# A change to a kernel

A Trainium2 kernel in raw Bass for eight cores. Each change is traced through the code before it is run; then its result is given, and at the end why.

## The inputs

From the reference program:

~~~python
kernel_name = 'mk_adaln_d2_jaxref_r8_2eeb36'
~~~

The reference program's inputs, by name, type and shape, before any split over the cores:

~~~text
L0_attn_x: float32 [16, 512, 128]
L0_attn_Wq: float32 [128, 512]
L0_attn_Wk: float32 [128, 512]
L0_attn_Wv: float32 [128, 512]
L0_attn_Wout: float32 [512, 128]
L0_attn_bout: float32 [128]
L0_ffn_w_gate: float32 [128, 8]
L0_ffn_w_expert: float32 [128, 128]
L0_ffn_b_expert: float32 [128]
L0_c: float32 [16, 128]
L0_wmod: float32 [128, 768]
L1_attn_Wq: float32 [128, 128]
L1_attn_Wk: float32 [128, 128]
L1_attn_Wv: float32 [128, 128]
L1_attn_bias_table: float32 [255, 16]
L1_attn_ln_gamma: float32 [128]
L1_attn_ln_beta: float32 [128]
L1_ffn_w_router: float32 [128, 8]
L1_ffn_w_gating: float32 [128, 8]
L1_ffn_w_gate: float32 [8, 128, 512]
L1_ffn_w_up: float32 [8, 128, 512]
L1_ffn_w_down: float32 [8, 512, 128]
L1_c: float32 [16, 128]
L1_wmod: float32 [128, 768]
~~~

## The kernel

This version passes the check below. Parts that the changes do not touch are left out, as marked.

~~~python
import numpy as np
import concourse.bass as bass
from concourse import mybir
from concourse.alu_op_type import AluOpType as ALU
from contextlib import ExitStack
F32 = mybir.dt.float32
F32R = mybir.dt.float32r
I32 = mybir.dt.int32
ACT = mybir.ActivationFunctionType
X = mybir.AxisListType.X
CORES = 8
BATCHES, S, D = 16, 512, 128
OWN = BATCHES // CORES
# ... lines 14 to 16 left out
P = 128
NC = S // P
# ... lines 19 to 29 left out
E1, FF = 8, 512
FC = FF // P
TEMP = 0.1
NH = 3
NU = 3
NF = E1 * FC
WARM = 11
LATE1 = ((), (0,), (1, 2), (3,), (4, 5), (6,), (7,), ())
def path_steps(total):
    first, last = total - OWN, total - 1
    steps, mixture = [], []
    def add(k, *s):
        steps.append((k, s))
# ... lines 43 to 65 left out
    def mix():
        if any(s[0] == "gu" for _, s in mixture):
            steps.append(mixture.pop(0))
            if mixture[0][1][0] == "down":
                steps.append(mixture.pop(0))
    for s in (("load",), ("init", 0), ("ln", 0), ("lnb", 0), ("init", 1), ("ht", 0), ("scb",),
              ("proj0", 0), ("v0", 0), ("v0", 1), ("gates",), ("xp",)):
# ... lines 73 to 78 left out
    for k in range(total):
        for p in range(PAIRS):
            maxima, turned = ahead(k, p)
            prev = (k, p - 1) if p else (k - 1, PAIRS - 1)
            for jc in range(NC):
# ... lines 84 to 97 left out
                if jc == 1 and 0 < PAIRS * k + p <= E1:
                    add(k, "expert", PAIRS * k + p - 1)
                if jc in (1, 2):
                    n = len(maxima) // 2
                    steps.extend(maxima[n * (jc - 1):n * jc])
                if jc == 3:
                    steps.append(turned)
# ... lines 105 to 109 left out
                if k < last:
# ... lines 111 to 116 left out
    for n, (k, g) in enumerate(groups):
        prev, nxt = groups[n - 1] if n else None, groups[n + 1] if n + 1 < len(groups) else None
        for jc in range(NC):
            for hp in range(2):
                add(k, "sc1", g, jc, hp)
                if n == jc == hp == 0:
                    add(last, "pv0", PAIRS - 1, NC - 1)
# ... lines 124 to 133 left out
                if n == 2 and not hp:
                    after0(last, (2, jc))
                if hp == 1:
                    if n == 0 and jc == 1:
                        add(last, "z0", PAIRS - 1)
                    if n == 0 and jc > 1:
                        add(last, ("zt", "rz0")[jc - 2], PAIRS - 1)
                    if n == 1:
                        after0(last, (1, jc))
                    if n == 2:
                        before1(last, (2, jc))
# ... lines 145 to 154 left out
                    if n == G + 1 and jc < 3:
                        add(first, *(("lnb", 4), ("ht", 3), ("route",))[jc])
                        if jc == 2:
                            mixture = mixture_steps(first)
                if k == last and g:
                    mix()
        if nxt:
            add(nxt[0], "mt1", nxt[1])
        if n + 2 < len(groups):
            add(groups[n + 2][0], "proj1", groups[n + 2][1])
# ... lines 165 to 180 stand in the diff
SIDE = {"gates", "mt0", "z0", "out0", "count", "full", "pos"}
def on_side(k, s, first):
    return s[0] in SIDE or (s[0] == "ht" and s[1] < 2) or (s[0] in ("mt1", "d1") and k == first)
class Batch:
    def __init__(self, path, k):
        self.path, self.k, self.col = path, k, path.cols[k]
        self.prefix, self.first, self.last = path.prefix(k), k == path.counted, k == len(path.cols) - 1
        self.par = k % 2
class Path:
    def __init__(self, cols):
        self.cols, self.counted, self.last = cols, len(cols) - OWN, len(cols) - 1
        self.steps = path_steps(len(cols))
        self.batches = [Batch(self, k) for k in range(len(cols))]
        self.slot, self.before, last, n = {}, {}, [None] * (NU + 1), 0
        for use in self.steps:
            if use[1][0] in UNITS:
                u = NU if on_side(*use, self.counted) else n % NU
                n += u < NU
                self.slot[use], self.before[use], last[u] = u, last[u], use
        self.last_aside = last[NU]
# ... lines 201 to 204 left out
JOINED = SHORT.steps.index((EARLY + 1, ("sc0", 0, 0)))
assert SHORT.steps[:JOINED] == LONG.steps[:JOINED] and (len(LONG.cols) - len(SHORT.cols)) % 6 % 3 == 0
class Signal:
    def __init__(self, sem, per, early, base=0):
        self.sem, self.per, self.early, self.base = sem, per, early, base
    def at(self, path, batch, n=0):
        assert -self.per <= n < self.per
        if n < 0:
            batch, n = batch - 1, n + self.per
        if batch < 0:
            return self.base
        has = self.early if path.prefix(batch) else self.per
        before = sum(self.early if path.prefix(k) else self.per for k in range(batch))
        return self.base + before + min(n + 1, has)
class Chain:
    def __init__(self, sem):
        self.sem, self.n = sem, 0
    def add(self):
        self.n += 1
        return 1
def build_program(nc, x, cT, wmod, wqkv0, wout0, bout0, wg0, we0, be0, wqk1, wv1T, table, t_last,
                  gamma, beta, wr1, wgu1, wd1, counted, out):
    ctx = ExitStack()
    with ctx:
        def sb(name, shape, dt=F32):
            return ctx.enter_context(nc.sbuf_tensor(name, shape, dt))
        def sem(name):
            return ctx.enter_context(nc.semaphore(name))
# ... lines 233 to 235 left out
        wo = sb("wo", [P, PAIRS, D])
        bo = sb("bo", [P, D])
        wg = sb("wg", [P, E0])
        we = sb("we", [P, D])
        be = sb("be", [P, D])
        w1 = sb("w1", [P, 2, 2, G, 3, QR], F32R)
        wv = sb("wv", [P, D])
        biasd = sb("biasd", [P, H1, 2 * P])
        tlast = sb("tlast", [P, H1])
        wr = sb("wr", [P, 2, E1])
        wgu = sb("wgu", [P, E1, 2, FF])
        wd = sb("wd", [P, E1, FC, D])
        wgate = sb("wgate", [P, 2, 2, D])
# ... lines 249 to 256 left out
        gam = sb("gam", [P, D])
        bet = sb("bet", [P, D])
        xin = sb("xin", [P, NC, D])
        gates = sb("gates", [P, 2, 4, D])
# ... lines 261 to 268 left out
        nrm = sb("nrm", [P, NC, D])
        h32 = sb("h32", [P, S])
        hT = sb("hT", [P, 2, S], F32R)
        xres = sb("xres", [P, 2, NC, D])
# ... lines 273 to 280 left out
        att = sb("att", [P, NC, D])
# ... lines 282 to 284 left out
        sm = sb("sm", [P, NC, 2, E1])
        sm2 = sb("sm2", [P, NC, 2, E1])
        sm3 = sb("sm3", [P, NC, E1])
        sc4 = sb("sc4", [P, 8, NC])
        cs = sb("cs", [P, NC, E0])
        oh = sb("oh", [P, NC, E0])
        ks = sb("ks", [P, S], F32R)
        rz1 = sb("rz1", [P, NC, HG])
        fT = sb("fT", [P, 2, S], F32R)
        cw = sb("cw", [P, 2, NC, E1])
# ... lines 295 to 300 stand in the diff
        X1 = [xs[:, i, :] for i in range(2)]
        K1 = [qk[:, i, :, :, :].rearrange("p a b n -> p (a b) n") for i in range(2)]
        OT = [oT[:, 0:2, :].rearrange("p a n -> p (a n)")[:, 0:S + 2 * P],
              oT[:, 2:4, :].rearrange("p a n -> p (a n)")[:, 0:S + 2 * P]]
        pairs_out = [hs[:, 0, :], hs[:, 1, :], oT[:, 2, :], oT[:, 3, :], oT[:, 0, :], oT[:, 1, :]]
        rz0 = th[:, 0, :]
        rzb = th[:, 1, :]
        zt = acc[:, :, :].rearrange("p c d -> p (c d)")
        scb = hs[:, 2, 0:2 * P].rearrange("p (l m) -> p l m", l=2)
        gbo = hs[:, 2, 2 * P:3 * P]
        gbe = hs[:, 2, 3 * P:4 * P]
        half = att
        vt = PS[:, 0, :].rearrange("p (c d) -> p c d", c=NC)
        gbeta = PS[:, 1, 0:D]
        tv = [PS[:, 1, (1 + i) * D:(2 + i) * D] for i in range(2)]
# ... lines 316 to 319 left out
        raw1 = xres[:, 1, 0:2, :]
# ... lines 321 to 323 left out
        t0 = xres[0:H1, 1, 2, 0:1]
        tabx = nc.dram_tensor("tabx", (H1, 384), F32).ap()
        ring = [ctx.enter_context(nc.psum_tensor(f"ring{u}", [P, 2, S], F32)) for u in range(NU)]
        O = ctx.enter_context(nc.psum_tensor("O", [P, S], F32))
        side = ctx.enter_context(nc.psum_tensor("Y", [P, 1, S], F32))
        ring.append(side)
        Y = side[:, 0, :].rearrange("p (c d) -> p c d", c=NC)
# ... lines 331 to 374 left out
        gu_ps = signal("gu_ps", NF, 0)
        down_ps = signal("down_ps", NF, 0)
# ... lines 377 to 392 left out
        wshi_up = signal("wshi_up", 2 * E1, 0)
        th_up = signal("th_up", NF, 0)
# ... lines 395 to 410 left out
        att_up = signal("att_up", G, 0)
        xf_up = signal("xf_up", 1, 0)
        rt_up = signal("rt_up", 1, 0)
        cw_up = signal("cw_up", 1, 0)
        hs_up = signal("hs_up", NF, 0)
        gs_up = signal("gs_up", NF, 0)
# ... lines 417 to 422 stand in the diff
        dve_a = Chain(sem("vector_a"))
        scb_up = signal("scb_up", 1, 1)
        xp_up = signal("xp_up", 1, 1)
        rstd_up = {n: signal(f"rstd_up{n}", 1, int(n < 2)) for n in range(5)}
        ps0_up = signal("ps0_up", 3 * PAIRS, 3 * PAIRS)
# ... lines 428 to 433 left out
        ws_up = signal("ws_up", 2 * E1, 0)
# ... lines 435 to 437 left out
        def freed_by(s):
            k = s[0]
            if k == "gates":
# ... lines 441 to 483 left out
            return gs_up, s[1]
        def run(eng, parts, chains=()):
            def walk(path, steps):
                for k, step in steps:
                    if step[0] in parts:
                        parts[step[0]](path.batches[k], *step[1:])
            walk(SHORT, SHORT.steps[:JOINED])
            counts = [c.n for c in chains]
            eng.wait_ge(flag_up.sem, flag_up.at(SHORT, EARLY - 1))
            with eng.If(eng.value_load(flag[0:1, 0:1], min_val=0, max_val=1) < 1):
                walk(SHORT, SHORT.steps[JOINED:])
            with eng.Else():
                for c, n in zip(chains, counts):
                    c.n = n
                walk(LONG, LONG.steps[JOINED:])
        def unit(ph, *s):
            return ring[ph.path.slot[ph.k, s]]
        def products(ph, e):
            return O[:, :].rearrange("p (c d) -> p c d", c=NC) if e % 2 and (ph.last or e == E1 - 1) else Y
        def turn(ph, n):
            return (n if ph.first else NF + n) % NH
        def pieces(ph, n):
            if n == NF - 2:
                return [] if ph.last else [(ph.path.batches[ph.k + 1], 0)]
# ... lines 508 to 511 left out
        def normed(ph, n):
            return xin[:, :, :] if n == 0 else att[:, :, :] if n == 3 else xres[:, ph.par, :, :]
        block = ctx.enter_context(nc.Block())
        @block.sync
        def _(sp):
# ... lines 517 to 545 left out
            def expert(ph, e):
                sp.dma_start(wgu[:, e, :, :], wgu1[:, e, :, :]).then_inc(s_ffn, 16)
                sp.dma_start(wd[:, e, :, :], wd1[:, e, :, :]).then_inc(s_ffn, 16)
# ... lines 549 to 554 left out
            def down(ph, n):
                if n == NF - 1:
                    for i in range(2):
                        rows = slice(2 * i, 2 * i + 2)
                        sp.wait_ge(fout_up.sem, fout_up.at(ph.path, ph.k, i))
                        sp.dma_start(ov[ph.col - BEFORE][:, rows, :], acc[:, rows, :]).then_inc(stored.sem, 16)
# ... lines 561 to 563 left out
        def _(pool):
# ... lines 565 to 585 left out
            def scb_step(ph):
# ... lines 587 to 589 left out
                pool.tensor_copy(scb, sT[:, :, ph.col:ph.col + 1].broadcast_to([P, 2, P])).then_inc(scb_up.sem, 1)
            def xp(ph):
# ... lines 592 to 596 left out
                pool.tensor_tensor(gbo, gates[:, ph.par, 0, :], bo[:, :], ALU.mult).then_inc(pool_a.sem, pool_a.add())
                pool.wait_ge(pool_a.sem, pool_a.n)
                pool.tensor_tensor(xres[:, ph.par, :, :], xin[:, :, :], gbo.unsqueeze(1).broadcast_to([P, NC, D]),
                                   ALU.add).then_inc(xp_up.sem, 1)
            def ln(ph, n):
# ... lines 602 to 604 left out
                pool.tensor_tensor(shift[:, :], negmean[:, :], rstd[:, :], ALU.mult).then_inc(rstd_up[n].sem, 1)
# ... lines 606 to 616 left out
            def gate0(ph):
                if ph.first:
                    pool.wait_ge(s_small, 160)
                pool.tensor_tensor(gbe, gates[:, ph.par, 1, :], be[:, :], ALU.mult).then_inc(pool_a.sem, pool_a.add())
                pool.wait_ge(pool_a.sem, pool_a.n)
                pool.wait_ge(y0_up.sem, y0_up.at(ph.path, ph.k))
                pool.tensor_tensor(nrm[:, :, :], nrm[:, :, :], gbe.unsqueeze(1).broadcast_to([P, NC, D]), ALU.add
                                   ).then_inc(yb_up.sem, 1)
            def v1(ph):
                t, last = ph.k, ph.path.last
                if ph.first:
                    pool.wait_ge(pv0_ps.sem, pv0_ps.at(ph.path, last, NC * PAIRS - 1))
                    pool.memset(V1[:, :, :, DH1:DH1 + 1], 1.0).then_inc(s_ones, 1)
                    pool.wait_ge(z0_ps.sem, z0_ps.at(ph.path, last, PAIRS - 1))
# ... lines 631 to 633 left out
                pool.tensor_tensor(vt.rearrange("p c (h m) -> p c h m", h=H1), V1[:, :, :, 0:DH1],
                                   tlast[:, :].unsqueeze(1).unsqueeze(3).broadcast_to([P, NC, H1, DH1]),
                                   ALU.mult).then_inc(vt_up.sem, 1)
            def tv_step(ph):
                t, gate = ph.k, gates[:, ph.par, 2, :]
                pool.tensor_tensor(gbeta, gate, bet[:, :], ALU.mult).then_inc(pool_a.sem, pool_a.add())
                pool.wait_ge(pool_a.sem, pool_a.n)
                pool.tensor_tensor(gate, gate, gam[:, :], ALU.mult).then_inc(g1_up.sem, 1)
                pool.wait_ge(nrm_up[2].sem, nrm_up[2].at(ph.path, t))
                pool.tensor_tensor(xres[:, ph.par, :, :], xres[:, ph.par, :, :],
                                   gbeta.unsqueeze(1).broadcast_to([P, NC, D]), ALU.add
                                   ).then_inc(xb_up.sem, 1)
            def proj1(ph, g):
                t = ph.k
                pool.wait_ge(lo1_up.sem, lo1_up.at(ph.path, t, 2 * g + 1))
                pool.wait_ge(s_rows, 3)
                for h in range(HG):
                    pool.tensor_scalar(K1[g % 2][:, h, :], as32(ks[:, :]), mask[:, h:h + 1], 1.0,
                                       ALU.mult, ALU.mult).then_inc(km_up.sem, 1)
# ... lines 653 to 658 stand in the diff
            pool.wait_ge(s_gconst, 22)
            run(pool, {"scb": scb_step, "xp": xp, "ln": ln,
                    "sum0": sum0, "gate0": gate0, "v1": v1,
                       "tv": tv_step, "proj1": proj1, "post1": post1, "gu": gu},
                [pool_a])
        @block.scalar
        def _(act):
            ID, EXP, TANH, COPY = ACT.Identity, ACT.Exp, ACT.Tanh, ACT.Copy
            act.wait_ge(s_c, 16)
            act.activation(cth, craw, TANH, scale=0.5).then_inc(s_th, 1)
            def init(ph, n):
                if n == 0:
                    act.wait_ge(s_const, 1)
                    act.activation(onesr[:, :], ones[:, :], COPY).then_inc(s_ones0, 1)
                if n == 1:
                    act.wait_ge(s_wq, 16)
                    for q in w0_parts:
                        act.activation(w0[:, 0, q], raw0[:, q], COPY).then_inc(s_whi, 1)
            def ht(ph, l):
                t, u, col = ph.k, unit(ph, "ht", l), ph.col
# ... lines 679 to 682 left out
                if l != 1:
                    to = hT if l < 3 else fTs[1 - ph.first]
                    act.activation(to[:, 0, :], u[:, 0, :], ID, bias=b, scale=c).then_inc(hhi_up[l].sem, 1)
                act.activation(h32[:, :], u[:, 0, :], ID, bias=b, scale=c).then_inc(h32_up[l].sem, 1)
            def lnb(ph, n):
                src = normed(ph, n)
                act.wait_ge(rstd_up[n].sem, rstd_up[n].at(ph.path, ph.k))
                for c in range(NC):
                    i = act.activation(nrm[:, c, :], src[:, c, :], ID, bias=shift[:, c:c + 1], scale=rstd[:, c:c + 1])
# ... lines 692 to 694 left out
            def v0(ph, i):
                act.wait_ge(v0_ps.sem, v0_ps.at(ph.path, ph.k, i))
                act.wait_ge(pv0_ps.sem, pv0_ps.at(ph.path, ph.k, -1))
                act.activation(V[:, 2 * i:2 * i + 2, :], unit(ph, "v0", i)[:, :, :], COPY).then_inc(v0_up.sem, 1)
            def proj0(ph, p):
                act.wait_ge(proj0_ps.sem, proj0_ps.at(ph.path, ph.k, p))
                act.activation(qk[:, p % 2, 0, :, :], unit(ph, "proj0", p)[:, :, :], COPY).then_inc(hi0_up.sem, 1)
            def mt0(ph, p):
                act.wait_ge(mt0_ps.sem, mt0_ps.at(ph.path, ph.k, p))
                act.activation(mrow[:, p % 2, :], unit(ph, "mt0", p)[:, 0, :], COPY).then_inc(m0_up.sem, 1)
            def sc0(ph, p, jc):
# ... lines 706 to 711 left out
                act.activation(Pt[:, jc, :, :], unit(ph, "sc0", p, jc)[:, :, :], EXP,
                               scale=SCALE0).then_inc(p0_up.sem, 1)
            def pv0(ph, p, jc):
# ... lines 715 to 720 left out
                act.activation(pairs_out[q % len(pairs_out)], O[:, :], COPY).then_inc(oc0_up.sem, 1)
            def z0(ph, p):
                act.wait_ge(z0_ps.sem, z0_ps.at(ph.path, ph.k, p))
                act.wait_ge(o0_up.sem, o0_up.at(ph.path, ph.k, p - 1))
                act.activation(rz0, unit(ph, "z0", p)[:, 0, :], COPY).then_inc(zc_up.sem, 1)
            def zt_step(ph, p):
                act.wait_ge(rz_up.sem, rz_up.at(ph.path, ph.k, p))
                act.activation(rzb.rearrange("p (b c) -> p b c", c=QR),
                               rzs[:, :].unsqueeze(2).broadcast_to([P, S // QR, QR]), COPY).then_inc(rzb_up.sem, 1)
# ... lines 730 to 732 left out
            def v1(ph):
                act.wait_ge(v1_ps.sem, v1_ps.at(ph.path, ph.k))
                if ph.first:
                    act.wait_ge(pv0_ps.sem, pv0_ps.at(ph.path, ph.path.last, NC * PAIRS - 1))
# ... lines 737 to 740 left out
                u = unit(ph, "v1")
                act.activation(V1[:, :, :, 0:DH1], u[:, 0, :].rearrange("p (c h m) -> p c h m", c=NC, h=H1),
                               COPY).then_inc(v1_up.sem, 1)
            def tv_step(ph):
                act.wait_ge(tv_ps.sem, tv_ps.at(ph.path, ph.k))
                act.activation(tv[1 - ph.first], unit(ph, "tv")[:, 0, 0:D], COPY).then_inc(tv_up.sem, 1)
            def proj1(ph, g):
                t = ph.k
                act.wait_ge(proj1_ps.sem, proj1_ps.at(ph.path, t, g))
                u = unit(ph, "proj1", g)
                act.activation(X1[g % 2][0:96, :], u[0:96, 0, :], COPY).then_inc(hi1_up.sem, 1)
                act.wait_ge(km_up.sem, km_up.at(ph.path, t, HG * g - 1))
                act.activation(ks[0:96, :], u[0:96, 1, :], COPY).then_inc(hi1_up.sem, 1)
            def mt1(ph, g):
                act.wait_ge(mt1_ps.sem, mt1_ps.at(ph.path, ph.k, g))
                act.activation(X1[g % 2][96:100, :], unit(ph, "mt1", g)[0:4, 0, :], COPY).then_inc(m1_up.sem, 1)
            def sc1(ph, g, jc, hp):
# ... lines 758 to 761 left out
                else:
                    act.wait_ge(pv0_ps.sem, pv0_ps.at(ph.path, ph.path.last, NC * (PAIRS - 1) + n))
                    act.wait_ge(ps0_up.sem, ps0_up.at(ph.path, ph.path.last, 3 * PAIRS - 1))
                act.activation(Pt[:, n % 4, :, :], unit(ph, "sc1", g, jc, hp)[:, :, :], EXP,
                               scale=SCALE1).then_inc(p1_up.sem, 1)
            def d1(ph, g):
# ... lines 768 to 771 left out
                act.activation(OT[g % 2][:, 0:S], O[:, :], COPY).then_inc(ot1_up.sem, 1)
                act.wait_ge(d1_ps.sem, d1_ps.at(ph.path, t, g))
                act.activation(OT[g % 2][:, S:S + 2 * P], unit(ph, "d1", g)[:, 0, 2 * P - 1::-1], COPY).then_inc(ot1_up.sem, 1)
            def weights(ph, m):
                if m == 0:
                    act.wait_ge(s_ffn, 32 * E1)
                hi_parts(ph, m)
            def route(ph):
                act.wait_ge(rt_up.sem, rt_up.at(ph.path, ph.k))
                act.activation(sm2[:, :, 0, :], sm[:, :, 0, :], EXP).then_inc(er_up.sem, 1)
                act.activation(sm2[:, :, 1, :], sm[:, :, 1, :], EXP, scale=1.0 / TEMP).then_inc(er_up.sem, 1)
# ... lines 783 to 788 stand in the diff
                if n >= 2 or not ph.first:
                    act.wait_ge(hs_up.sem, hs_up.at(ph.path, f, n - 2))
                act.activation(th[:, n % 2, :], unit(ph, "gu", n)[:, 0, :], TANH, scale=0.5).then_inc(th_up.sem, 1)
                for b, m in pieces(ph, n):
                    hi_parts(b, m)
            def hi_parts(ph, m):
# ... lines 795 to 799 left out
                act.activation(ws[:, i, 0, :, :], wgu[:, e, :, q * 256:(q + 1) * 256], COPY
                               ).then_inc(wshi_up.sem, 1)
            run(act, {"init": init, "weights": weights, "lnb": lnb, "norm1": norm1, "ht": ht, "v0": v0, "proj0": proj0, "mt0": mt0, "sc0": sc0,
                    "pv0": pv0, "z0": z0, "zt": zt_step, "gate0": gate0, "v1": v1,
                      "tv": tv_step, "proj1": proj1, "mt1": mt1, "sc1": sc1, "d1": d1, "route": route, "gu": gu})
        @block.vector
        def _(dve):
            dve.memset(ones[:, :], 1.0).then_inc(s_const, 1)
            dve.memset(as32(xs[96:128, :, :]), 0.0).then_inc(s_rows, 1)
            def init(ph, n):
                if n == 0:
                    dve.wait_ge(s_th, 1)
                    dve.scalar_tensor_tensor(cth, cth, 1.0, craw, ALU.add, ALU.mult).then_inc(s_silu, 1)
                    dve.wait_ge(s_silu, 1)
                    dve.tensor_scalar(sT[:, :, :], cth, 0.5, None, ALU.mult).then_inc(s_silu, 1)
# ... lines 815 to 825 left out
                if n == 3:
                    dve.wait_ge(s_w1, 16)
                    for k in range(2):
                        r = (raw1[:, k, :].rearrange("p (g m) -> p g m", g=G).unsqueeze(2)
                             .broadcast_to([P, G, 3, QR]))
# ... lines 831 to 840 left out
            def gates_step(ph):
                t, n = ph.k, 1 if ph.prefix else 4
                dve.wait_ge(gates_ps.sem, gates_ps.at(ph.path, t))
                gp = unit(ph, "gates")[:, 0, 0:n * D].rearrange("p (k d) -> p k d", k=n)
                g, hv = gates[:, ph.par, 0:n, :], half[:, 0:n, :]
                dve.tensor_scalar(hv, gp, 0.0, 0.5, ALU.is_ge, ALU.subtract).then_inc(A.sem, A.add())
                dve.wait_ge(A.sem, A.n)
                dve.scalar_tensor_tensor(g, hv, 4.0, gp, ALU.mult, ALU.mult).then_inc(A.sem, A.add())
                dve.wait_ge(A.sem, A.n)
                dve.scalar_tensor_tensor(g, g, 0.5, hv, ALU.max, ALU.mult).then_inc(gates_up.sem, 1)
            def ln(ph, n):
# ... lines 852 to 862 left out
                dve.tensor_scalar(negmean[:, :], mv[:, :, 0], -1.0, None, ALU.mult)
# ... lines 864 to 870 left out
            def proj0(ph, p):
                i = p % 2
                dve.wait_ge(hi0_up.sem, hi0_up.at(ph.path, ph.k, p))
                dve.tensor_tensor(qk[:, i, 1, :, :], unit(ph, "proj0", p)[:, :, :], as32(qk[:, i, 0, :, :]),
                                  ALU.subtract).then_inc(lo0_up.sem, 1)
            def max0(ph, p, k):
                t = ph.k
                dve.wait_ge(max0_ps.sem, max0_ps.at(ph.path, t, 4 * p + k))
                dve.tensor_reduce(nm0[:, k, 0:65:64], unit(ph, "max0", p, k)[:, :, :], X,
# ... lines 880 to 887 left out
            def rz0_step(ph, p):
# ... lines 889 to 893 left out
                dve.tensor_tensor(o, o, rz0, ALU.mult).then_inc(o0_up.sem, 1)
            def wide(g):
                return g.unsqueeze(1).broadcast_to([P, NC, D])
            def out0(ph):
                t, xr = ph.k, xres[:, ph.par, :, :]
# ... lines 899 to 901 left out
                dve.tensor_tensor(nrm[:, :, :], y, wide(gates[:, ph.par, 0, :]), ALU.mult).then_inc(ga0_up.sem, 1)
                dve.wait_ge(ga0_up.sem, ga0_up.at(ph.path, t))
                dve.wait_ge(xp_up.sem, xp_up.at(ph.path, t))
                dve.tensor_tensor(xr, xr, nrm[:, :, :], ALU.add).then_inc(A.sem, A.add())
# ... lines 906 to 908 left out
            def gate0(ph):
# ... lines 910 to 920 left out
                dve.tensor_tensor(nrm[:, :, :], y, wide(gates[:, ph.par, 1, :]), ALU.mult).then_inc(y0_up.sem, 1)
# ... lines 922 to 925 left out
            def choose(lg, t):
# ... lines 927 to 930 left out
                dve.scalar_tensor_tensor(sm3[:, :, :], sm[:, :, 0, :], 0.0,
                                         rev[:, :].unsqueeze(1).broadcast_to([P, NC, E0]),
                                         ALU.is_equal, ALU.mult).then_inc(A.sem, A.add())
# ... lines 934 to 938 left out
            def count(ph):
# ... lines 940 to 947 left out
                dve.scalar_tensor_tensor(cs[:, 0, :], cs[:, 1, :], valid[:, ph.col:ph.col + 1], cs[:, 0, :],
                                         ALU.mult, ALU.add).then_inc(counts_up.sem, 1)
            def full(ph):
                dve.wait_ge(full_ps.sem, full_ps.at(ph.path, ph.k))
                dve.tensor_reduce(sc4[:, 0, 0:1], unit(ph, "full")[:, 0, 0:E0], X, ALU.min).then_inc(A.sem, A.add())
                dve.wait_ge(A.sem, A.n)
                dve.scalar_tensor_tensor(flag[:, :], sc4[:, 0, 0:1], float(CAP), valid[:, EARLY:EARLY + 1],
                                         ALU.is_lt, ALU.mult).then_inc(flag_up.sem, 1)
            def pos(ph):
                t, xr = ph.k, xres[:, ph.par, :, :]
                dve.wait_ge(pos_ps.sem, pos_ps.at(ph.path, t))
                ps = unit(ph, "pos")[:, 0, 0:NC * E0].rearrange("p (c e) -> p c e", c=NC)
                dve.scalar_tensor_tensor(sm3[:, :, :], ps, float(CAP), oh[:, :, :], ALU.is_le, ALU.mult
# ... lines 961 to 965 left out
                dve.tensor_tensor(sc4[:, 5, :], sc4[:, 4, :], sc4[:, 3, :], ALU.mult).then_inc(A.sem, A.add())
                dve.wait_ge(A.sem, A.n)
                dve.wait_ge(yb_up.sem, yb_up.at(ph.path, t))
                for c in range(NC):
                    i = dve.scalar_tensor_tensor(xr[:, c, :], nrm[:, c, :], sc4[:, 5, c:c + 1], xr[:, c, :],
                                                 ALU.mult, ALU.add)
                i.then_inc(A.sem, A.add())
                dve.wait_ge(A.sem, A.n)
            def proj1(ph, g):
                t = ph.k
                u = unit(ph, "proj1", g)
# ... lines 977 to 982 left out
            def max1(ph, g, k):
# ... lines 984 to 986 left out
                dve.tensor_reduce(nm1[:, g % 2, 2 * half:2 * half + 2, h], unit(ph, "max1", g, k)[:, :, :], X,
                                  ALU.max, negate=True).then_inc(max1_up.sem, 1)
            def nat(ph, g):
                t = ph.k
                dve.wait_ge(nat_ps.sem, nat_ps.at(ph.path, t, g))
                u = unit(ph, "nat", g)
# ... lines 993 to 997 left out
                dve.tensor_tensor(a, o[:, :, :, 0:DH1],
                                  rz1[:, :, :].unsqueeze(3).broadcast_to([P, NC, HG, DH1]), ALU.mult).then_inc(A.sem, A.add())
                dve.wait_ge(A.sem, A.n)
                dve.tensor_tensor(a[:, 0:2], a[:, 0:2], d[:, :, :, 0:DH1], ALU.add).then_inc(att_up.sem, 1)
            def post1(ph):
                dve.wait_ge(tv_up.sem, tv_up.at(ph.path, ph.k))
                dve.wait_ge(att_up.sem, att_up.at(ph.path, ph.k, G - 1))
                dve.tensor_tensor(att[:, :, :], att[:, :, :], wide(tv[1 - ph.first]), ALU.add).then_inc(A.sem, A.add())
                dve.wait_ge(A.sem, A.n)
                ln(ph, 3)
            def gain1(ph):
                t, xr = ph.k, xres[:, ph.par, :, :]
                dve.wait_ge(nrm_up[3].sem, nrm_up[3].at(ph.path, t))
                dve.wait_ge(g1_up.sem, g1_up.at(ph.path, t))
                dve.tensor_tensor(nrm[:, :, :], nrm[:, :, :], wide(gates[:, ph.par, 2, :]), ALU.mult
# ... lines 1013 to 1015 left out
                dve.tensor_tensor(xr, nrm[:, :, :], xr, ALU.add).then_inc(xf_up.sem, 1)
                dve.wait_ge(xf_up.sem, xf_up.at(ph.path, t))
            def route(ph):
                t = ph.k
                dve.wait_ge(route_ps.sem, route_ps.at(ph.path, t))
                lg = unit(ph, "route")[:, 0, 0:NC * 2 * E1].rearrange("p (c k e) -> p (c k) e", c=NC, k=2)
# ... lines 1022 to 1024 left out
                dve.tensor_tensor(d, lg, sc4[:, 0:2, :].rearrange("p a c -> p (a c)").unsqueeze(2)
                                  .broadcast_to([P, 2 * NC, E1]), ALU.subtract).then_inc(rt_up.sem, 1)
# ... lines 1027 to 1029 left out
                dve.tensor_tensor(sm3[:, :, :], sm2[:, :, 0, :], sm2[:, :, 1, :], ALU.mult).then_inc(A.sem, A.add())
# ... lines 1031 to 1034 left out
                dve.tensor_tensor(sc4[:, 4, :], s2v[:, :, 0], s2v[:, :, 1], ALU.mult).then_inc(A.sem, A.add())
                dve.wait_ge(A.sem, A.n)
                dve.tensor_tensor(sm3[:, :, :], sm3[:, :, :], w8(sc4[:, 4, :]), ALU.mult).then_inc(A.sem, A.add())
# ... lines 1038 to 1044 left out
                dve.tensor_tensor(cw[:, ph.par, :, :], sm3[:, :, :], w8(sc4[:, 6, :]), ALU.mult).then_inc(cw_up.sem, 1)
            def lo_parts(ph, m):
                f = ph.k
                e, q, i = m // 4, (m // 2) % 2, (m // 2) % 2
                dve.wait_ge(wshi_up.sem, wshi_up.at(ph.path, f, m // 2))
                dve.tensor_tensor(ws[:, i, 1, :, :], wgu[:, e, :, q * 256:(q + 1) * 256],
                                   as32(ws[:, i, 0, :, :]), ALU.subtract).then_inc(ws_up.sem, 1)
            def gu(ph, n):
                f = ph.k
# ... lines 1054 to 1067 stand in the diff
                    for c in range(NC):
                        i = dve.tensor_scalar(acc[:, c, :], ys[:, c, :], w[:, c, e:e + 1], None, ALU.mult)
# ... lines 1070 to 1081 stand in the diff
                    dve.wait_ge(A.sem, A.n)
                    dve.tensor_tensor(acc[:, :, :], acc[:, :, :], xr, ALU.add).then_inc(A.sem, A.add())
                    return
                for c in range(NC):
                    i = dve.scalar_tensor_tensor(vt[:, c, :], ys[:, c, :], w[:, c, e:e + 1], gates[:, ph.par, 3, :],
                                                 ALU.mult, ALU.mult)
                    if c % 2:
                        half_out, done = slice(c - 1, c + 1), (last_up if c < NC - 1 else acc_up)
# ... lines 1090 to 1092 left out
                        dve.tensor_tensor(acc[:, half_out, :], acc[:, half_out, :], vt[:, half_out, :], ALU.add
                                          ).then_inc(fout_up.sem, 1)
            run(dve, {"init": init, "gates": gates_step, "ln": ln, "gain1": gain1, "ht": ht, "proj0": proj0,
                    "max0": max0, "zt": zt_step, "rz0": rz0_step,
                      "out0": out0, "gate0": gate0, "count": count, "full": full, "pos": pos, "proj1": proj1,
                      "max1": max1, "nat": nat, "weights": lo_parts, "post1": post1, "route": route, "gu": gu, "down": down}, [dve_a])
        @block.tensor
        def _(pe):
            def mm(o, lhsT, rhs, start=True, stop=True, **k):
                return pe.matmul(o, lhsT, rhs, start=start, stop=stop, **k)
            pe.wait_ge(s_const, 1)
            for _ in range(WARM):
                mm(O[:, 0:P], ones[:, :], ones[:, :])
# ... lines 1106 to 1108 left out
            for k in range(8):
                i = mm(mp[:, k, :], rawm[:, k, :], sT[:, k // 4, :])
# ... lines 1111 to 1121 left out
            def split3(o, w_hi, w_lo, m_hi, m_lo):
                mm(o, w_hi, m_hi, stop=False)
                mm(o, w_lo, m_hi, start=False, stop=False)
                return mm(o, w_hi, m_lo, start=False)
            def gates_step(ph):
                u = claim(ph, "gates")
# ... lines 1128 to 1130 left out
                if ph.prefix:
                    i = mm(u[:, 0, 0:D], scb[:, 0, :], wgate[:, 0, 0, :])
                else:
                    for l in range(2):
                        i = mm(u[:, 0, 256 * l:256 * l + 256], scb[:, l, :],
# ... lines 1136 to 1155 left out
            def proj0(ph, p):
# ... lines 1157 to 1162 left out
                for k in range(2):
                    mm(u[:, k, :], w0[:, 0, cols[k]], hT[:, 0, :], stop=False)
                    mm(u[:, k, :], w0[:, 1, cols[k]], hT[:, 0, :], start=False, stop=False)
                pe.wait_ge(hlo_up[0].sem, hlo_up[0].at(ph.path, t))
                for k in range(2):
                    i = mm(u[:, k, :], w0[:, 0, cols[k]], hT[:, 1, :], start=False)
# ... lines 1169 to 1217 left out
            def out0(ph):
# ... lines 1219 to 1222 left out
                for p in range(PAIRS):
                    o = pairs_out[(PAIRS * t + p) % len(pairs_out)]
                    pe.wait_ge(o0_up.sem, o0_up.at(ph.path, t, p))
                    for c in range(NC):
                        i = mm(u[:, 0, c * P:(c + 1) * P], o[:, c * P:(c + 1) * P], wo[:, p, :],
                               start=p == 0 and c == 0, stop=p == PAIRS - 1 and c == NC - 1,
                               skip_group_check=True)
# ... lines 1230 to 1246 left out
            def full(ph):
                u = claim(ph, "full")
                pe.wait_ge(counts_up.sem, counts_up.at(ph.path, ph.k))
                mm(u[:, 0, 0:E0], ones[:, :], cs[:, 0, :]).then_inc(full_ps.sem, 1)
# ... lines 1251 to 1257 left out
            def v1(ph):
                u = claim(ph, "v1")
                pe.wait_ge(h32_up[2].sem, h32_up[2].at(ph.path, ph.k))
                for c in range(NC):
                    i = mm(u[:, 0, c * P:(c + 1) * P], h32[:, c * P:(c + 1) * P], wv[:, :])
                i.then_inc(v1_ps.sem, 1)
            def tv_step(ph):
                u = claim(ph, "tv")
                pe.wait_ge(vt_up.sem, vt_up.at(ph.path, ph.k))
                for c in range(NC):
                    i = mm(u[:, 0, 0:D], ones[:, :], vt[:, c, :], start=c == 0, stop=c == NC - 1)
# ... lines 1269 to 1280 left out
            def max1(ph, g, k):
# ... lines 1282 to 1286 left out
                for j in range(2):
                    c = 2 * half + j
                    i = mm(u[:, j, :], X1[b][0:96, c * P:(c + 1) * P], K1[b][0:96, h, :])
# ... lines 1290 to 1296 left out
            def sc1(ph, g, jc, hp):
# ... lines 1298 to 1300 left out
                for i2 in range(2):
                    i = mm(u[:, i2, :], K1[b][:, 2 * hp + i2, jc * P:(jc + 1) * P], X1[b][:, :])
                i.then_inc(sc1_ps.sem, 1)
            def pv1(ph, g, jc):
# ... lines 1305 to 1311 left out
                elif jc == 0:
                    pe.wait_ge(oc0_up.sem, oc0_up.at(ph.path, ph.path.last, PAIRS - 1))
                for h in range(HG):
                    i = mm(O[QR * h:QR * h + QR, :], V1[:, jc, HG * g + h, :], Pt[:, (n + h // 2) % 4, h % 2, :],
                           start=jc == 0, stop=jc == NC - 1)
                i.then_inc(pv1_ps.sem, 1)
            def d1(ph, g):
# ... lines 1319 to 1322 left out
                for h in range(HG):
                    hh = HG * g + h
                    r = slice(QR * h, QR * h + QR)
                    mm(u[r, 0, 0:2 * P], V1[:, 3, hh, :], biasd[:, hh, :], stop=False)
                    i = mm(u[r, 0, P:2 * P], V1[:, 2, hh, :], biasd[:, hh, 0:P], start=False)
# ... lines 1328 to 1336 left out
            def route(ph):
                u = claim(ph, "route")
                pe.wait_ge(h32_up[3].sem, h32_up[3].at(ph.path, ph.k))
                for c in range(NC):
                    i = mm(u[:, 0, 16 * c:16 * c + 16], h32[:, c * P:(c + 1) * P],
                           wr[:, :, :].rearrange("p k e -> p (k e)"))
                i.then_inc(route_ps.sem, 1)
            def gu(ph, n):
                f = ph.k
                u, to = claim(ph, "gu", n), fTs[1 - ph.first]
                if n == 0:
                    pe.wait_ge(hlo_up[3].sem, hlo_up[3].at(ph.path, f))
                i2, c0 = (n // 2) % 2, 128 * (n % 2)
                pe.wait_ge(ws_up.sem, ws_up.at(ph.path, f, n // 2))
                for k in range(2):
                    i = split3(u[:, k, :], ws[:, i2, 0, k, c0:c0 + P], ws[:, i2, 1, k, c0:c0 + P],
                               to[:, 0, :], to[:, 1, :])
# ... lines 1354 to 1360 stand in the diff
                    pe.wait_ge(sig.sem, sig.at(ph.path, k, m))
                if fc == 0 and ph.first and e == E1 - 1:
# ... lines 1363 to 1371 stand in the diff
                     "pos": pos, "v1": v1, "tv": tv_step, "proj1": proj1, "max1": max1, "mt1": mt1, "sc1": sc1, "pv1": pv1,
                     "d1": d1, "nat": nat, "route": route, "gu": gu, "down": down})
def kernel(L0_attn_x, L0_attn_Wq, L0_attn_Wk, L0_attn_Wv, L0_attn_Wout, L0_attn_bout, L0_ffn_w_gate,
           L0_ffn_w_expert, L0_ffn_b_expert, L0_c, L0_wmod, L1_attn_Wq, L1_attn_Wk, L1_attn_Wv,
           L1_attn_bias_table, L1_attn_ln_gamma, L1_attn_ln_beta, L1_ffn_w_router, L1_ffn_w_gating,
           L1_ffn_w_gate, L1_ffn_w_up, L1_ffn_w_down, L1_c, L1_wmod):
# ... lines 1378 to 1381 left out
    wmod = np.stack([np.asarray(L0_wmod).reshape(D, 6, D), np.asarray(L1_wmod).reshape(D, 6, D)], axis=1)
# ... lines 1383 to 1385 left out
    shared = {
# ... lines 1387 to 1401 left out
        "wd1": a(np.asarray(L1_ffn_w_down).reshape(E1, FC, P, D).transpose(2, 0, 1, 3)),
    }
    inputs = []
    for core in range(CORES):
# ... lines 1406 to 1412 left out
    out = nc.dram_tensor("out", (OWN, S, D), F32, kind="ExternalOutput").ap()
# ... lines 1414 to 1416 left out
~~~

## The check

Each version is built for the chip and then run in the instruction-level simulator with its race detector on. The run must end, and the outputs must be finite and agree with the reference within bounds. A version can fail by a data race, a semaphore race, a deadlock, NaN or inf, wrong values, a read of memory that it has not written, or a refusal by the build. The simulator fills memory that was never written with NaN and refuses most reads of bytes that still belong to an earlier tile.

## Change 1, to the kernel above

~~~diff
--- before.py
+++ after.py
@@ -165,16 +165,19 @@
     for s in (("pv1", G - 1, NC - 1), ("d1", G - 1), ("nat", G - 1), ("post1",), ("norm1",), ("gain1",), ("ln", 4), ("lnb", 4), ("ht", 3), ("route",)):
         add(last, *s)
         mix()
-    rest, then = mixture[-2:], mixture_steps(last)
+    rest, then = mixture[-2:], mixture_steps(last, True)
     steps += mixture[:-2] + [then[0], rest[0], then[1], rest[1]] + then[2:]
     return steps
-def mixture_steps(k):
+def mixture_steps(k, ends=False):
     steps = []
     for n in range(NF + 2):
         if n < NF:
             steps.append((k, ("gu", n)))
         if n >= 2:
             steps.append((k, ("down", n - 2)))
+    if ends:
+        i = steps.index((k, ("gu", NF - 1)))
+        steps[i - 1:i + 1] = steps[i], steps[i - 1]
     return steps
 UNITS = {"gates", "ht", "v0", "proj0", "max0", "mt0", "sc0", "z0", "out0", "gate0", "pos", "v1", "tv",
          "proj1", "max1", "mt1", "sc1", "d1", "nat", "route", "gu", "count", "full"}
@@ -295,6 +298,7 @@
         hs = sb("hs", [P, NH, S])
         th = sb("th", [P, 2, S])
         acc = sb("acc", [P, NC, D])
+        wdg = sb("wdg", [P, 2, FC, D])
         ws = (w0[:, :, :].rearrange("p a n -> p (a n)")[:, 0:4 * FF]
               .rearrange("p (a b k m) -> p a b k m", a=2, b=2, k=2))
         V1 = V[:, :, :].rearrange("p c (h m) -> p c h m", h=H1)
@@ -417,6 +421,11 @@
         acc_up = signal("acc_up", E1, 0)
         fout_up = signal("fout_up", 2, 0)
         last_up = signal("last_up", 1, 0)
+        half_ps = sem("half_of_last_product")
+        s_lasths = sem("last_hidden_units")
+        s_copied = sem("last_up_units_copied")
+        s_fold = sem("gate_in_last_experts")
+        s_gated = sem("others_gated")
         full_ps = signal("full_ps", 1, 0, 1)
         flag_up = signal("flag_up", 1, 0, 1)
         counts_up = signal("counts_up", 1, 1)
@@ -653,6 +662,8 @@
             def post1(ph):
                 ln(ph, 3)
             def gu(ph, n):
+                if ph.last and n == NF - 1:
+                    return
                 pool.wait_ge(gs_up.sem, gs_up.at(ph.path, ph.k, n))
                 pool.tensor_tensor(hs[:, turn(ph, n), :], hs[:, turn(ph, n), :], th[:, n % 2, :], ALU.mult
                                    ).then_inc(hs_up.sem, 1)
@@ -783,6 +794,13 @@
             def gu(ph, n):
                 f = ph.k
                 act.wait_ge(gu_ps.sem, gu_ps.at(ph.path, f, n))
+                if ph.last and n == NF - 1:
+                    act.wait_ge(hs_up.sem, hs_up.at(ph.path, f, n - 2))
+                    act.activation(th[:, n % 2, :], unit(ph, "gu", n)[:, 0, :], TANH, scale=0.5).then_inc(th_up.sem, 1)
+                    act.wait_ge(down_ps.sem, down_ps.at(ph.path, f, n - NH))
+                    act.activation(hs[:, turn(ph, n), :], unit(ph, "gu", n)[:, 1, :], COPY, scale=0.5
+                                   ).then_inc(s_copied, 1)
+                    return
                 if n >= NH or not ph.first:
                     act.wait_ge(down_ps.sem, down_ps.at(ph.path, f, n - NH))
                 act.activation(hs[:, turn(ph, n), :], unit(ph, "gu", n)[:, 1, :], COPY, scale=0.5)
@@ -1054,14 +1072,44 @@
                 dve.wait_ge(th_up.sem, th_up.at(ph.path, f, n))
                 dve.scalar_tensor_tensor(th[:, n % 2, :], th[:, n % 2, :], 1.0, unit(ph, "gu", n)[:, 0, :],
                                          ALU.add, ALU.mult).then_inc(gs_up.sem, 1)
+                if ph.last and n == NF - 1:
+                    dve.wait_ge(gs_up.sem, gs_up.at(ph.path, f, n))
+                    dve.wait_ge(s_copied, 1)
+                    dve.tensor_tensor(hs[:, turn(ph, n), :], hs[:, turn(ph, n), :], th[:, n % 2, :], ALU.mult
+                                      ).then_inc(s_lasths, 1)
                 for b, m in pieces(ph, n):
                     lo_parts(b, m)
+            def gate_last(ph, n):
+                xr, gate = xres[:, ph.par, :, :], gates[:, ph.par, 3, :]
+                for i in range(2):
+                    if n == 5 + 4 * i:
+                        dve.tensor_tensor(wdg[:, i, :, :], wd[:, E1 - 2 + i, :, :],
+                                          gate.unsqueeze(1).broadcast_to([P, FC, D]), ALU.mult).then_inc(s_fold, 1)
+                if n == FC * (E1 - 2) + 1:
+                    dve.wait_ge(acc_up.sem, acc_up.at(ph.path, ph.k, E1 - 3))
+                    dve.tensor_tensor(acc[:, :, :], acc[:, :, :], wide(gate), ALU.mult).then_inc(A.sem, A.add())
+                    dve.wait_ge(A.sem, A.n)
+                    dve.tensor_tensor(acc[:, :, :], acc[:, :, :], xr, ALU.add).then_inc(s_gated, 1)
             def down(ph, n):
                 f, e = ph.k, n // FC
+                if ph.last:
+                    gate_last(ph, n)
                 if n % FC != FC - 1:
                     return
+                xr, ys, w = xres[:, ph.par, :, :], products(ph, e), cw[:, ph.par, :, :]
+                if ph.last and e == E1 - 1:
+                    dve.wait_ge(acc_up.sem, acc_up.at(ph.path, f, e - 1))
+                    for c in range(NC):
+                        if c == 0:
+                            dve.wait_ge(half_ps, 1)
+                        if c == 2:
+                            dve.wait_ge(down_ps.sem, down_ps.at(ph.path, f, n))
+                        i = dve.scalar_tensor_tensor(acc[:, c, :], ys[:, c, :], w[:, c, e:e + 1], acc[:, c, :],
+                                                     ALU.mult, ALU.add)
+                        if c % 2:
+                            i.then_inc(fout_up.sem, 1)
+                    return
                 dve.wait_ge(down_ps.sem, down_ps.at(ph.path, f, n))
-                xr, ys, w = xres[:, ph.par, :, :], products(ph, e), cw[:, ph.par, :, :]
                 if e == 0:
                     dve.wait_ge(cw_up.sem, cw_up.at(ph.path, f))
                     dve.wait_ge(stored.sem, stored.at(ph.path, f, -1))
@@ -1070,12 +1118,14 @@
                     i.then_inc(acc_up.sem, 1)
                     return
                 dve.wait_ge(acc_up.sem, acc_up.at(ph.path, f, e - 1))
+                if ph.last and e == E1 - 2:
+                    dve.wait_ge(s_gated, 1)
                 if e < E1 - 1:
                     for c in range(NC):
                         i = dve.scalar_tensor_tensor(acc[:, c, :], ys[:, c, :], w[:, c, e:e + 1], acc[:, c, :],
                                                      ALU.mult, ALU.add)
                     i.then_inc(acc_up.sem, 1)
-                    if e < E1 - 2:
+                    if ph.last or e < E1 - 2:
                         return
                     dve.wait_ge(acc_up.sem, acc_up.at(ph.path, f, e))
                     dve.tensor_tensor(acc[:, :, :], acc[:, :, :], wide(gates[:, ph.par, 3, :]), ALU.mult).then_inc(A.sem, A.add())
@@ -1354,7 +1404,10 @@
                 i.then_inc(gu_ps.sem, 1)
             def down(ph, n):
                 f, e, fc = ph.k, n // FC, n % FC
-                pe.wait_ge(hs_up.sem, hs_up.at(ph.path, f, n))
+                if ph.last and n == NF - 1:
+                    pe.wait_ge(s_lasths, 1)
+                else:
+                    pe.wait_ge(hs_up.sem, hs_up.at(ph.path, f, n))
                 if n == 0 and ph.first:
                     k, prev = ph.path.last_aside
                     sig, m = freed_by(prev)
@@ -1363,9 +1416,15 @@
                     pe.wait_ge(ot1_up.sem, ot1_up.at(ph.path, ph.path.last, 2 * G - 2))
                 elif fc == 0:
                     pe.wait_ge(acc_up.sem, acc_up.at(ph.path, f, e - 2 if ph.last else e - 1))
+                w = wd[:, e, fc, :]
+                if ph.last and e >= E1 - 2:
+                    pe.wait_ge(s_fold, e - E1 + 3)
+                    w = wdg[:, e - E1 + 2, fc, :]
                 for c in range(NC):
-                    i = mm(products(ph, e)[:, c, :], hs[:, turn(ph, n), c * P:(c + 1) * P], wd[:, e, fc, :],
+                    i = mm(products(ph, e)[:, c, :], hs[:, turn(ph, n), c * P:(c + 1) * P], w,
                            start=fc == 0 and c == 0, stop=fc == FC - 1 and c == NC - 1, skip_group_check=True)
+                    if ph.last and n == NF - 1 and c == 1:
+                        i.then_inc(half_ps, 1)
                 i.then_inc(down_ps.sem, 1)
             run(pe, {"gates": gates_step, "ht": ht, "v0": v0, "proj0": proj0, "max0": max0, "mt0": mt0,
                      "sc0": sc0, "pv0": pv0, "z0": z0, "out0": out0, "gate0": gate0, "count": count, "full": full,
~~~

### Trace

1. Hunks in order.
- `mixture_steps(last, True)` swaps `("gu", 31)` with the step before it.
- `wdg` is a new SBUF tensor [128, 2, 4, 128] fp32, 4096 B per partition.
- Five plain semaphores are added: `half_ps`, `s_lasths`, `s_copied`, `s_fold`, `s_gated`.
- Pool `gu` returns early at n = 31 of the last batch.
- ACT `gu` at n = 31 does TANH first, then copies into `hs` and increments `s_copied`.
- DVE `gu` at n = 31 forms the product that Pool formed. `gate_last` folds the gate into `wdg` and `acc`. `down` for e = 7 is split in halves.
- The PE takes `wdg` for e = 6 and 7, waits on `s_lasths`, and increments `half_ps` after c = 1 of n = 31.

2. The swap. `mixture_steps` emits gu30, down28, gu31, down29, down30, down31. The index i is that of gu31 and i-1 is down28, so the result is gu30, gu31, down28, down29, down30, down31. The order among the gu steps is unchanged, so the rotation of `ring` slots is unchanged. The last batch's first steps, used as `then[0]` and `then[1]`, are untouched.

3. Can gu31 on the PE close a cycle? It claims the unit that gu28 used, three ring units back. The table ends in `return gs_up, s[1]`, so it depends on DVE gu28, which comes earlier on DVE. Its weights need `ws_up` for piece 15, fed by `pieces` at an earlier n; at n = NF-2 the last batch returns `[]`. Part of `pieces` is left out, but gu30 already uses n // 2 = 15. No new dependency is seen.

4. Does DVE gu31 wait on something behind it? It waits for `s_copied`, which ACT gives after `down_ps` for 31-3 = 28. PE down28 waits for `hs_up` 28 (Pool, from gs_up 28), for `acc_up` e-2 = 5, and for `s_fold` >= 7-8+3 = 2. DVE gives `acc_up` 5 in down23 and the two `s_fold` increments in down5 and down9. All of these precede gu31 on DVE. ACT also needs `hs_up` 29, which Pool forms from gs_up 29. The chain has no cycle.

5. The `hs` slot. `turn` gives (32+31) % 3 = 0, and down28 reads (32+28) % 3 = 0. ACT overwrites the slot only after `down_ps` 28. DVE then reads it after `s_copied`, and PE reads it after `s_lasths`. `th[:, 1, :]` is last read by Pool at n = 29; ACT's wait on `hs_up` n-2 covers that. DVE waits for its own `gs_up` 31 before reading `th` back. Pool's missing `hs_up` 31 had its reader in PE down31, which now waits on `s_lasths`. This slot is ordered.

6. PSUM banks in gu31. The ring unit is [128, 2, 512] fp32, one bank per k. TANH reads bank k = 0; DVE reads it after `th_up`. ACT's later copy reads `[:, 1, :]`, which is the other bank. No conflict arises there.

7. The folded gate. At n = 5, DVE writes `wdg[:, 0]` from `wd[:, 6]`, and at n = 9 `wdg[:, 1]` from `wd[:, 7]`. ACT waits `s_ffn` for 32*8 = 256 before the weight copies, and DVE follows through `wshi_up`, so `wd` has landed. The PE waits 1 for e = 6 and 2 for e = 7, matching the completion of each write. The operands are SBUF fp32 with equal shapes [128, 4, 128]. The broadcast over FC multiplies output column d by gate d, which is the right axis.

8. The accumulator. At n = 25 DVE waits for `acc_up` 5, given at down23, multiplies `acc` by the gate, waits on A, adds `xr` and increments `s_gated`. At n = 27 (e = 6), `s_gated` >= 1 precedes the read of `acc`. The result is gate*sum(0..5) + xr + w6*gate*y6, and then + w7*gate*y7. The value equals the old formula. The old tail with `vt` is skipped for the last batch, and its `last_up` had only an unseen reader in that tail. The other batch keeps the old branch, since `if ph.last or e < E1 - 2` returns early only where intended.

9. Stores. `fout_up` is incremented at c = 1 and c = 3, and SP waits for i = 0 and 1 before storing rows 0:2 and 2:4. DVE writes rows 2 and 3 while rows 0 and 1 are being stored; the bytes are disjoint.

10. Now the half signal. For e = 7 of the last batch, `products` gives `O[:, :]`, since e % 2 is 1 and `ph.last` holds. O is [128, 512] fp32, 2048 B per partition: a single bank. In down31 the PE runs c = 0 (columns 0 to 127), c = 1 (128 to 255, then `i.then_inc(half_ps, 1)`), c = 2 (256 to 383) and c = 3 (384 to 511, `down_ps`). Nothing makes the PE stop after c = 1.

11. What does DVE do after `half_ps`? It runs `scalar_tensor_tensor(acc[:, 0, :], ys[:, 0, :], ...)` and the same for c = 1, reading O's columns 0 to 255 over all 128 partitions. The wait on `down_ps` comes only at c = 2. Does the earlier `acc_up` wait for e = 6 delay this past c = 3? No: that increment is from DVE's own down27, before `s_lasths` was even given. So DVE sits at `half_ps` and wakes while matmuls c = 2 and 3 are still writing.

12. Are disjoint columns enough? The Trainium skill's page "PSUM — Partial Sum Buffer" states that a TensorE write and a VectorE read on one bank and quadrant at once raise a collision, disjoint columns included, with wrong data for the reader. All four quadrants are shared here. The values in columns 0 to 255 are final by the in-order matmuls, so the byte dependence is sound, but the bank accesses are unordered.

13. Do other products have the same fault? For e = 6 the bank is Y, read after `down_ps` 27, while the PE moves to O for e = 7. Those are separate banks. down28 enters O after `acc_up` 5, so the reader of e = 5 is done. The fault is confined to down31.

14. Space: `wdg` adds 4096 B; the total cannot be formed, because many `sb` lines are left out. The 5 new semaphores cannot be totalled either.

15. Weighing. The schedule, fold and hidden-unit hand-over close. What remains is DVE reading bank O between `half_ps` and `down_ps` while the PE writes c = 2 and 3 into the same bank, with no semaphore between. It should be met on every schedule at the end of the taken branch. The forecast is a bank conflict reported as a data race; the doubt left is whether the detector counts disjoint columns of one bank.

Verdict before the run: it fails with a data race (chance of passing: 27 in 100).

### Result

The version failed with a data race.

~~~text
PsumBankConflict: PSUM bank conflict (core 0): DVE READ(O) and the earlier PE WRITE(O) both use PSUM bank 6, partitions 0-31, and nothing orders them: the earlier instruction is PE instruction #2414 and engine DVE is only synchronized with PE instructions through #2412.
Prior Instruction I-13712 :  PE Matmult out=[dt.float32@O_set+384:[[512, 128], [1, 128]]] in=[dt.float32@wdg_set+896:[[1024, 128], [1, 128]], dt.float32@hs_set+384:[[1536, 128], [1, 128]]] start_tensor_calc=False stop_tensor_calc=True tile_size=(128, 128) tile_position=(0, 0)  update:S[down_ps]++1
Current Instruction I-7148 : DVE TensorScalarPtr wait:S[half_of_last_product]>=1 out=[dt.float32@acc_set:[[512, 128], [1, 128]]] in=[dt.float32@O_set:[[512, 128], [1, 128]], dt.float32@cw_set+39:[[64, 128], [1, 1]], dt.float32@acc_set:[[512, 128], [1, 128]]] op0=AluOpType.mult reverse0=False op1=AluOpType.add reverse1=False apply_transpose=False is_tensor_scalar_addr=False is_scalar_tensor_tensor=True is_tensor_tensor_scan=False negate_second_output=False 
~~~

## Trying a fix

Steps 10 to 12 found it: bank 6 is `O`; `half_ps` orders DVE only through PE #2412, while PE #2414, the c = 3 matmul, still writes there. The halves need separate banks. `Y` can take c = 2 and 3 once `acc_up` 6 frees it.

~~~diff
--- before.py
+++ after.py
@@ -1105,4 +1105,5 @@
                         if c == 2:
                             dve.wait_ge(down_ps.sem, down_ps.at(ph.path, f, n))
+                            ys = Y
                         i = dve.scalar_tensor_tensor(acc[:, c, :], ys[:, c, :], w[:, c, e:e + 1], acc[:, c, :],
                                                      ALU.mult, ALU.add)
@@ -1416,12 +1417,15 @@
                     pe.wait_ge(ot1_up.sem, ot1_up.at(ph.path, ph.path.last, 2 * G - 2))
                 elif fc == 0:
-                    pe.wait_ge(acc_up.sem, acc_up.at(ph.path, f, e - 2 if ph.last else e - 1))
+                    pe.wait_ge(acc_up.sem, acc_up.at(ph.path, f, e - 2 if ph.last and e < E1 - 1 else e - 1))
                 w = wd[:, e, fc, :]
                 if ph.last and e >= E1 - 2:
                     pe.wait_ge(s_fold, e - E1 + 3)
                     w = wdg[:, e - E1 + 2, fc, :]
+                apart = ph.last and e == E1 - 1
                 for c in range(NC):
-                    i = mm(products(ph, e)[:, c, :], hs[:, turn(ph, n), c * P:(c + 1) * P], w,
-                           start=fc == 0 and c == 0, stop=fc == FC - 1 and c == NC - 1, skip_group_check=True)
+                    o = Y if apart and c >= 2 else products(ph, e)
+                    i = mm(o[:, c, :], hs[:, turn(ph, n), c * P:(c + 1) * P], w,
+                           start=fc == 0 and (c == 0 or (apart and c == 2)),
+                           stop=fc == FC - 1 and (c == NC - 1 or (apart and c == 1)), skip_group_check=True)
                     if ph.last and n == NF - 1 and c == 1:
                         i.then_inc(half_ps, 1)
~~~

After `half_ps` the PE writes only `Y`, while DVE reads `O`; DVE turns to `Y` after `down_ps` 31. Each bank gets its own start matmul. The new wait for `acc_up` 6 closes no cycle, since DVE gives it in down27, before gu30 and gu31. No space is added. The remaining risk is a second fault behind the first, likely in left-out lines or in the hand-over of `hs`, and it weighs less than the clear ordering. Chance of passing: 85 in 100.

The patched version passed the check.

The split does not order DVE's reads of `O` against the c = 2 and c = 3 matmuls; it moves those writes to another bank, so no order is needed between them. The pass bears this out, with `half_ps` and the halved `fout_up` kept; the patched version was not run on a chip. It gives up one overlap: the PE used to be free to begin the last batch's e = 7 product after `acc_up` 5, and now waits for `acc_up` 6. The separate start and stop flags were not tested alone.

## Why change 1 failed

The deciding rule is on the Trainium skill's PSUM page: a TensorE write and a VectorE read must be ordered per bank and quadrant, not per column. Before the change, `dve.wait_ge(down_ps.sem, down_ps.at(ph.path, f, n))` stood ahead of DVE's first read of the product, so the matmuls of all four column blocks had completed. On a chip the read could return wrong data, and the run would end with an error status, if the accesses overlap (not run).

The trace in hindsight. Steps 10 to 12 decided it, and they hold. The result settles step 15's doubt: the detector does count disjoint columns of one bank. Steps 3 and 14 leaned on left-out lines (`claim`, `pieces`, the `sb` list); the patched version keeps the swap and `wdg`, so those places hold under the check. Step 13 found `Y` and O free of conflict when e = 6 hands over to e = 7; the patch brings `Y` into e = 7 as well, which is why the wait had to move to `acc_up` 6.

To carry over. When a consumer is released partway through a run of matmuls, check which bank and quadrants the remaining matmuls write: final columns do not make a read safe while the PE still writes that bank and quadrants.
